# A change to a kernel

A Trainium2 kernel in Tile. Each change is traced through the code before it is run; then its result is given, and at the end why.

## The inputs

From the reference program:

~~~python
kernel_name = 'mk_sandwich_d2_jaxref_r8_2c8213'
~~~

The reference program's inputs, by name, type and shape:

~~~text
L0_attn_x: float32 [1, 1024, 256]
L0_attn_w_qkv: float32 [6144, 256]
L0_attn_w_out: float32 [256, 2048]
L0_ffn_W_up: float32 [1024, 256]
L0_ffn_W_gate: float32 [1024, 256]
L0_ffn_W_down: float32 [256, 1024]
L1_attn_Wdq: float32 [64, 256]
L1_attn_Wuq: float32 [256, 64]
L1_attn_Wdkv: float32 [64, 256]
L1_attn_Wuk: float32 [256, 64]
L1_attn_Wuv: float32 [256, 64]
L1_attn_Wo: float32 [256, 256]
L1_ffn_lut: float32 [16]
L1_ffn_gate_idx: int32 [688, 256]
L1_ffn_up_idx: int32 [688, 256]
L1_ffn_down_idx: int32 [256, 688]
~~~

## The kernel

This version passes the check below.

~~~python
import math
from contextlib import ExitStack
import concourse.bass as bass
import concourse.tile as tile
from concourse import mybir
from concourse.masks import make_causal_mask, make_identity
from concourse._compat import with_exitstack
F16 = mybir.dt.float16
BF16 = mybir.dt.bfloat16
F32 = mybir.dt.float32
I32 = mybir.dt.int32
AF = mybir.ActivationFunctionType
ALU = mybir.AluOpType
AX = mybir.AxisListType
PSUM = bass.MemoryType.PSUM
P = 128
T = 1024
NT = T // P
C = 256
H = 16
HD = 128
E0 = 1024
E1 = 688
EPS = 1e-5
XS = 16.0
WS = 256.0
QS = 8.0
QEV = QS / (XS * WS)
OWS = 1024.0
ASC = QS * OWS
LNP = 12.0 * math.log(2.0)
MSC = 1.0 / (QS * QS * 4.0)
ESC = 1.0 / (QS * QS * math.sqrt(HD))
VMS = 1024.0
G1S = 1024.0
H1S = 2.0 ** -20
D1S = 1024.0
QT = 2
GROUPS = [((h, h + 1), ((0, 4), (4, 8))) for h in range(0, 12, 2)]
GROUPS += [((12, 13, 14, 15), ((0, 2), (2, 4), (4, 6), (6, 8)))]
DB = 2
DM = 2
LEAD = 3
PRATE = 1.2
KB = 5
VB = 3
OTB = 4
PTB = 3
GB = 3
MTB = 3
AP32, APH, QP32, QPH = 3, 4, 2, 3
SLOT = 3.8
PREP0 = 60.0
PSTEP = 1.0
RATE = 1.0
HI_MOD, HI_DVE = 2, 1
POST = ((0, 2), (2, 4), (4, 6), (6, 8))
TAGS = (("m", "p"), ("m", "p"), ("m", "p"), ("m", "p", "o"))
SLOTB = 5.0
LOP = 0.75
L0ONLY = False
@with_exitstack
def sandwich(ctx, tc, x, wqk, wv, wo, wu, wg, wd, wdc, wuq, wuqn, wdqn, wukn, wuvn, wot,
             lut, eidx, sgn, out):
    nc = tc.nc
    pool = lambda c, name, bufs, **k: c.enter_context(tc.tile_pool(name=name, bufs=bufs, **k))
    cp = pool(ctx, "const", 1)
    ps = pool(ctx, "ps", 1, space=PSUM)
    wp = pool(ctx, "work", 2)
    pw = pool(ctx, "weights", 1)
    kp = pool(ctx, "kv", 1)
    proj = ExitStack()
    ap = pool(proj, "proj", 1)
    qp = None
    def bank(tag, name):
        return ps.tile([P, 512], F32, tag=tag, name=name)
    def split(hi, lo, src, scale):
        nc.scalar.activation(hi, src, AF.Copy, scale=scale)
        nc.vector.scalar_tensor_tensor(lo, src, scale, hi, ALU.mult, ALU.subtract)
    def mm(dst, pairs, start=True, stop=True):
        n = len(pairs)
        for k, (l, r) in enumerate(pairs):
            nc.tensor.matmul(dst, l, r, start=start and k == 0, stop=stop and k == n - 1)
    def ln_stats(srcs, name):
        n = len(srcs)
        mv = wp.tile([P, n, 2], F32, tag="mv", name=f"mv_{name}")
        for i, s in enumerate(srcs):
            st = wp.tile([P, 6], F32, tag="bst", bufs=4, name=f"st_{name}_{i}")
            nc.vector.bn_stats(st, s)
            nc.vector.bn_aggr(mv[:, i, :], st)
        v = wp.tile([P, n], F32, tag="lnv", name=f"v_{name}")
        nc.vector.tensor_scalar(v, mv[:, :, 1], EPS, None, ALU.add)
        y = wp.tile([P, n], F32, tag="lny", name=f"y_{name}")
        nc.vector.tensor_scalar(y.bitcast(I32), v.bitcast(I32), -0.5, float(0x5F3759DF), ALU.mult, ALU.add)
        t = wp.tile([P, n], F32, tag="lnt", name=f"t_{name}")
        for _ in range(3):
            nc.vector.tensor_tensor(t, y, y, ALU.mult)
            nc.vector.scalar_tensor_tensor(t, t, -0.5, v, ALU.mult, ALU.mult)
            nc.vector.scalar_tensor_tensor(y, t, 1.5, y, ALU.add, ALU.mult)
        m = wp.tile([P, n], F32, tag="lnm", name=f"m_{name}")
        nc.vector.scalar_tensor_tensor(m, mv[:, :, 0], -1.0, y, ALU.mult, ALU.mult)
        return y, m
    def ln_apply(dst, src, y, m, i, eng):
        eng.tensor_scalar(dst, src, y[:, i:i + 1], m[:, i:i + 1], ALU.mult, ALU.add)
    def norm_T(src, n, name, tag, hi=None, lo=None, full=None):
        y, m = ln_stats([src[:, i, :] for i in range(n)], name)
        xn = wp.tile([P, n, C], F32, tag="xn", bufs=1, name=f"xn_{name}")
        for i in range(n):
            ln_apply(xn[:, i, :], src[:, i, :], y, m, i, nc.gpsimd if i % 2 else nc.vector)
        pt = bank(tag, f"xt_{name}")
        for ct in range(2):
            for i in range(n):
                nc.tensor.transpose(pt[:, (ct * n + i) * P:(ct * n + i + 1) * P], xn[:, i, ct * P:(ct + 1) * P], ident)
        pv = pt[:, :2 * n * P].rearrange("p (c t) -> p c t", c=2)
        if full is not None:
            nc.scalar.copy(full, pv)
        else:
            split(hi, lo, pv, XS)
    def residual(xc, src, n, name):
        y, m = ln_stats([src(i) for i in range(n)], name)
        for i in range(n):
            r = wp.tile([P, C], F32, tag="res", bufs=1, name=f"r_{name}_{i}")
            ln_apply(r, src(i), y, m, i, nc.gpsimd)
            nc.gpsimd.tensor_tensor(xc[:, i, :], xc[:, i, :], r, ALU.add)
    def softmax_tile(s, n, w, hw, scale, sums, name, hi_dve):
        nb = wp.tile([P, n], F32, tag="nb", bufs=4, name=f"nb{name}")
        if n == 1:
            sv = s[:, :w]
        else:
            sv = s[:, :n * hw].rearrange("p (n k) -> p n k", n=n)[:, :, :w]
        nc.vector.tensor_reduce(nb, sv, AX.X, ALU.max, negate=True)
        nc.vector.tensor_scalar(nb, nb, scale, LNP, ALU.mult, ALU.add)
        rp, pb, hb = (ap, AP32, APH) if qp is None else (qp, QP32, QPH)
        p32 = rp.tile([P, n * w], F32, tag="p32", bufs=pb, name=f"p{name}")
        for u in range(n):
            nc.scalar.activation(p32[:, u * w:(u + 1) * w], s[:, u * hw:u * hw + w], AF.Exp,
                                 bias=nb[:, u:u + 1], scale=scale, accum_out=sums[u])
        ph = rp.tile([P, 2, n * w], F16, tag="phl", bufs=hb, name=f"ph{name}")
        if hi_dve:
            nc.vector.tensor_copy(ph[:, 0, :], p32)
        else:
            nc.scalar.copy(ph[:, 0, :], p32)
        c = n * w if qp is None else int(n * w * LOP) // 64 * 64
        nc.gpsimd.tensor_tensor(ph[:, 1, :c], p32[:, :c], ph[:, 0, :c], ALU.subtract)
        if c < n * w:
            nc.vector.tensor_tensor(ph[:, 1, c:], p32[:, c:], ph[:, 0, c:], ALU.subtract)
        return ph.rearrange("p a k -> p (a k)")
    ident = cp.tile([P, P], F32, name="ident")
    make_identity(nc, ident)
    acc = cp.tile([P, NT, C], F32, name="acc")
    xTh = ap.tile([P, 2, T], F16, name="xTh")
    xTl = ap.tile([P, 2, T], F16, name="xTl")
    for t0 in range(0, NT, 2):
        xc = ap.tile([P, 2, C], F32, tag="lf", bufs=2, name=f"xi{t0}")
        for i in range(2):
            (nc.sync, nc.scalar)[i].dma_start(out=xc[:, i, :], in_=x[(t0 + i) * P:(t0 + i + 1) * P, :])
        sl = slice(t0 * P, (t0 + 2) * P)
        norm_T(xc, 2, f"l0{t0}", "mp"[t0 // 2 % 2], xTh[:, :, sl], xTl[:, :, sl])
    wsp, kts, qts, vts, ots, wos, raws = {}, {}, {}, {}, {}, {}, {}
    pairs, sums, pos, rbs = {}, {}, {}, {}
    def w_load(kind, a):
        if kind in "qk":
            t = ap.tile([P, 2, P], F32, tag="wqkr", bufs=2, name=f"wr{kind}{a}")
            nc.sync.dma_start(out=t, in_=wqk[a[0], :, "qk".index(kind)])
        else:
            t = ap.tile([P, 2, C], F32, tag="wraw", bufs=1, name=f"wr{kind}{a}")
            nc.sync.dma_start(out=t, in_=(wv if kind == "v" else wo)[a[0]])
        raws[kind, a] = t
    def w_split(kind, a):
        if kind in "qk":
            t = ap.tile([P, 2, 2, P], F16, tag="wqks", bufs=2, name=f"ws{kind}{a}")
        elif kind == "v":
            t = ap.tile([P, 2, 2, C], F16, tag="wvs", name=f"ws{kind}{a}")
        else:
            t = kp.tile([P, 2, 2, C], F16, tag="wos", bufs=2, name=f"ws{kind}{a}")
        split(t[:, 0], t[:, 1], raws.pop((kind, a)), OWS if kind == "o" else WS)
        wsp[kind, a] = t
    def qk_piece(kind, a, store, n, d0, c0, w):
        key = a if kind == "q" else a[0]
        if key not in store:
            store[key] = (ap if kind == "q" else kp).tile([P, 2, n], F16, tag=kind, bufs=KB if kind == "k" else 2,
                                                          name=f"{kind}{a}")
        dst, ws = store[key], wsp[kind, a]
        pq = bank("p", f"p{kind}{a}_{d0}")
        mm(pq[:, :w], [(ws[:, i, ct, :], b[:, ct, c0:c0 + w])
                       for i, b in ((0, xTh), (0, xTl), (1, xTh)) for ct in range(2)])
        split(dst[:, 0, d0:d0 + w], dst[:, 1, d0:d0 + w], pq[:, :w], QEV)
        if kind == "q" and a[0] in LATE:
            nc.sync.dma_start(out=qd[a[0] - LATE[0], :, :, c0:c0 + w], in_=dst[:, :, d0:d0 + w])
    def q_load(h, t0, nt):
        qts[h, t0, 1] = kp.tile([P, 2, nt * P], F16, tag="qb", bufs=3, name=f"ql{h}_{t0}")
        nc.sync.dma_start(out=qts[h, t0, 1], in_=qd[h - LATE[0], :, :, t0 * P:(t0 + nt) * P])
    def v_piece(g, i):
        if g not in vts:
            vts[g] = kp.tile([P, 2, NT, C], F16, tag="v", bufs=VB, name=f"v{g}")
        ws, vt = wsp["v", (g,)], vts[g]
        pv = bank("p", f"pv{g}_{i}")
        for j in range(2):
            mm(pv[:, j * C:(j + 1) * C], [(b[:, ct, (i + j) * P:(i + j + 1) * P], ws[:, a, ct, :])
                                          for a, b in ((0, xTh), (1, xTh), (0, xTl)) for ct in range(2)])
        pvv = pv.rearrange("p (i c) -> p i c", i=2)
        split(vt[:, 0, i:i + 2, :], vt[:, 1, i:i + 2, :], pvv, QEV)
    def stage_a(h, t0, i, pk, pi, pn):
        nm = f"{h}_{i}"
        if pi == 0:
            pairs[pk] = wp.tile([P, 2 * NT, pn * P], F16, tag="pT", bufs=PTB, name=f"pT{nm}")
            sums[pk] = wp.tile([P, pn], F32, tag="sm", bufs=6, name=f"sm{nm}")
        pT, sm, qt, kt = pairs[pk], sums[pk], qts[(h, t0, 1) if h in LATE else (h, t0)], kts[h]
        qs = slice((i - t0) * P, (i - t0 + 1) * P)
        s = ps.tile([P, T], F32, tag="s", bufs=2, name=f"s{nm}")
        for a, b in ((0, 0), (0, 1), (1, 0)):
            for j in range(2):
                js = slice(j * 512, (j + 1) * 512)
                nc.tensor.matmul(s[:, js], qt[:, a, qs], kt[:, b, js],
                                 start=(a == 0 and b == 0), stop=(a == 1))
        ph = softmax_tile(s, 1, T, T, ESC, [sm[:, pi:pi + 1]], nm, False)
        nc.sync.dma_start_transpose(out=pT[:, :, pi * P:(pi + 1) * P], in_=ph)
    def stage_b0(pk, n):
        ri = wp.tile([P, n], F32, tag="ri", bufs=3, name=f"ri{pk}")
        nc.vector.reciprocal(ri, sums.pop(pk))
        pr = bank("p", f"pr{pk}")
        for i in range(n):
            nc.tensor.transpose(pr[:, i * P:(i + 1) * P], ri[:, i:i + 1].to_broadcast([P, P]), ident)
        rbs[pk] = wp.tile([P, n * P], F32, tag="rb", name=f"rb{pk}")
        nc.scalar.copy(rbs[pk], pr[:, :n * P])
    def stage_b1(h, pk, n, part):
        if part == 0:
            pos[pk] = bank("o", f"po{pk}")
        vt, pT, po = vts[h // 2], pairs[pk], pos[pk]
        hc = (h % 2) * HD
        kbs = range(part * NT // n, (part + 1) * NT // n)
        mm(po[:, :n * P], [(vt[:, a, kb, hc:hc + HD], pT[:, b * NT + kb, :])
                           for kb in kbs for a, b in ((0, 0), (0, 1), (1, 0))], part == 0, part == n - 1)
    def stage_b2(h, t0, i0, pk, n, nt):
        if i0 == t0:
            ots[h, t0] = kp.tile([P, 2, nt * P], F16, tag="ot", bufs=OTB, name=f"ot{h}_{t0}")
        ot = ots[h, t0]
        o32 = wp.tile([P, n * P], F32, tag="o32", name=f"o32{pk}")
        nc.vector.tensor_tensor(o32, pos.pop(pk)[:, :n * P], rbs.pop(pk), ALU.mult)
        os_ = slice((i0 - t0) * P, (i0 - t0 + n) * P)
        nc.scalar.copy(ot[:, 0, os_], o32)
        nc.gpsimd.tensor_tensor(ot[:, 1, os_], o32, ot[:, 0, os_], ALU.subtract)
    def out_proj(heads, t0, t1, i, first):
        n = min(2, t1 - i)
        pa = bank("m", f"pa{heads[0]}_{i}")
        for u in range(n):
            qs = slice((i + u - t0) * P, (i + u - t0 + 1) * P)
            mm(pa[:, u * C:(u + 1) * C], [(ots[h, t0][:, a, qs], wsp["o", (h // 2,)][:, b, h % 2, :])
                                          for h in heads for a, b in ((0, 0), (0, 1), (1, 0))])
        dst = acc[:, i:i + n, :].rearrange("p u c -> p (u c)")
        if first:
            nc.scalar.activation(dst, pa[:, :n * C], AF.Copy, scale=1.0 / ASC)
        else:
            nc.vector.scalar_tensor_tensor(dst, pa[:, :n * C], 1.0 / ASC, dst, ALU.mult, ALU.add)
    mk = mv_ = None
    prep_done = []
    ev = []
    chunk_at = {}
    def at(slot, f, *a):
        ev.append((slot, len(ev), f, a))
    LATE = GROUPS[-1][0]
    dp = pool(ctx, "dram", 1, space=bass.MemoryType.DRAM)
    qd = dp.tile([len(LATE), P, 2, T], F16, name="qd")
    need = []
    u = pk = 0
    for gi, (heads, chunks) in enumerate(GROUPS):
        if gi < len(GROUPS) - 1:
            order = [(h, c, [c] if h == heads[-1] else []) for h in heads for c in chunks]
        else:
            order = [(h, c, [c] if h == heads[-1] else []) for c in chunks for h in heads]
        for h, (t0, t1), done in order:
            nt = t1 - t0
            if True:
                if t0 == 0:
                    if h % 2 == 0:
                        need += [(u + DB + 1, v_piece, "v", (h // 2,), (h // 2, i)) for i in range(0, NT, 2)]
                    need += [(u, qk_piece, "k", (h,), ("k", (h,), kts, T, j, j, 512)) for j in (0, 512)]
                if h not in LATE:
                    need.append((u, qk_piece, "q", (h, t0), ("q", (h, t0), qts, nt * P, 0, t0 * P, nt * P)))
                else:
                    if t0 == 0:
                        need += [(u - 2, qk_piece, "q", (h, j), ("q", (h, j), qts, 512, 0, j * P, 512)) for j in (0, 4)]
                    at(u - 2.5, q_load, h, t0, nt)
                for i0 in range(t0, t1, QT):
                    n = min(QT, t1 - i0)
                    for pi in range(n):
                        at(u + pi, stage_a, h, t0, i0 + pi, pk, pi, n)
                        at(u + n + DB + pi + 0.4, stage_b1, h, pk, n, pi)
                    at(u + n + DB + 0.3, stage_b0, pk, n)
                    at(u + n + DB + n - 0.2, stage_b2, h, t0, i0, pk, n, nt)
                    pk += 1
                    u += n
            for k, i in enumerate(range(t0, t1, 2) if done else ()):
                for hs in [heads[j:j + 4] for j in range(0, len(heads), 4)]:
                    at(u + DB + 3 + k + 0.6, out_proj, hs, t0, t1, i, gi == 0)
            chunk_at[t0] = u + DB + 5
    last = 1e9
    wfirst = {}
    for d, f, kind, key, a in sorted(need, key=lambda t: -t[0]):
        last = min(d - LEAD, last - 1.0 / PRATE)
        at(last, f, *a)
        wfirst[kind, key] = last
    for (kind, key), sl in list(wfirst.items()):
        if kind == "v":
            wfirst["o", key] = sl + 10
    for (kind, key), sl in wfirst.items():
        at(sl - 4, w_load, kind, key)
        at(sl - 1.5, w_split, kind, key)
    proj_end = max(e[0] for e in ev if e[2] in (qk_piece, v_piece, w_split))
    ub = 12 * NT
    def clock(slot):
        return slot * SLOT + max(0, slot - ub) * (SLOTB - SLOT)
    def l0_stream():
        nonlocal qp, mk, mv_
        t = -1e9
        for slot, _, f, a in sorted(ev, key=lambda e: e[:2]):
            if clock(slot) > t:
                t = clock(slot)
                yield t
            if slot > proj_end and qp is None:
                while not prep_done:
                    yield t
                proj.close()
                qp = pool(ctx, "post", 1)
                mk = qp.tile([P, 8, T], F16, name="mk")
                mv_ = qp.tile([P, NT, H, 2, 16], F16, name="mvv")
            f(*a)
    tq = {}
    gwd = dp.tile([6, P, 2, 768], F16, name="gwd")
    E = {}
    def prep_stream(t):
        yield t
        sg = E["sg"] = cp.tile([P, 4], F32, name="sg")
        nc.sync.dma_start(out=sg, in_=sgn)
        ones = cp.tile([P, P], F32, name="ones")
        nc.gpsimd.memset(ones, 1.0)
        E["idb"] = cp.tile([P, P], BF16, name="idb")
        make_identity(nc, E["idb"])
        E["cmask"] = cp.tile([P, P], BF16, name="cmask")
        make_causal_mask(nc, E["cmask"], -1e30)
        yield t
        ab = cp.tile([P, 3, 4], F32, name="ab")
        wsrc = {"u": wu, "g": wg, "d": wd}
        def raw_load(nm, j, k):
            raw = ap.tile([P, 512], F32, tag="praw", bufs=2, name=f"r{k}{nm}{j}")
            nc.sync.dma_start(out=raw, in_=wsrc[nm][:, j * 512:(j + 1) * 512])
            return raw
        for k, nm in enumerate("ugd"):
            for j in range(4):
                raw = raw_load(nm, j, "a")
                nc.scalar.activation(raw, raw, AF.Abs, accum_out=ab[:, k, j:j + 1])
                t += 3 * PSTEP
                yield t
        asum = cp.tile([P, 3], F32, name="asum")
        nc.vector.tensor_reduce(asum, ab, AX.X, ALU.add)
        pa = bank("m", "pabs")
        nc.tensor.matmul(pa[:, :3], ones, asum, start=True, stop=True)
        tsc = cp.tile([P, 3], F32, name="tsc")
        nc.vector.tensor_scalar(tsc, pa[:, :3], 1.0 / (E0 * C), 1e-8, ALU.mult, ALU.add)
        thr = cp.tile([P, 2, 3], F32, name="thr")
        nc.vector.tensor_scalar(thr[:, 0, :], tsc, 0.5, None, ALU.mult)
        nc.vector.tensor_scalar(thr[:, 1, :], tsc, -0.5, None, ALU.mult)
        E["tanh"] = cp.tile([P, 1], F32, name="tanh_s")
        nc.vector.tensor_scalar(E["tanh"], tsc[:, 0:1], 0.5 / XS, None, ALU.mult)
        ysc = E["ysc"] = cp.tile([P, 1], F32, name="ysc")
        nc.vector.tensor_tensor(ysc, tsc[:, 0:1], tsc[:, 1:2], ALU.mult)
        nc.vector.tensor_tensor(ysc, ysc, tsc[:, 2:3], ALU.mult)
        for k, nm in enumerate("ugd"):
            tq[nm] = pw.tile([P, 2048], F16, name=f"tq{nm}")
            for j in range(4):
                sl = slice(j * 512, (j + 1) * 512)
                raw = raw_load(nm, j, "q")
                ng = ap.tile([P, 512], F16, tag="png", name=f"ng{nm}{j}")
                nc.vector.tensor_scalar(ng, raw, thr[:, 1, k:k + 1], None, ALU.is_lt)
                nc.vector.scalar_tensor_tensor(tq[nm][:, sl], raw, thr[:, 0, k:k + 1], ng, ALU.is_gt, ALU.subtract)
                t += 3 * PSTEP
                yield t
        wdcs = E["wdcs"] = pw.tile([P, 2, P], F32, name="wdcs")
        nc.sync.dma_start(out=wdcs, in_=wdc)
        qkw = E["qkw"] = pw.tile([P, T], F32, name="qkw")
        nc.sync.dma_start(out=qkw[64:128, :], in_=wuq)
        nat = ap.tile([P, 3, 2, 64], F32, tag="praw", bufs=2, name="nat")
        for j, src in enumerate((wuqn, wukn, wuvn)):
            nc.sync.dma_start(out=nat[:, j], in_=src)
        wots = ap.tile([P, 2, C], F32, tag="praw", bufs=2, name="wots")
        nc.sync.dma_start(out=wots, in_=wot)
        wdqs = ap.tile([64, C], F32, tag="png", name="wdqs")
        nc.sync.dma_start(out=wdqs, in_=wdqn)
        t += 3 * PSTEP
        yield t
        pg = bank("m", "pg")
        mm(pg[:64, :64], [(nat[:, 0, j, :], nat[:, 1, j, :]) for j in range(2)])
        gs = ap.tile([64, 64], F32, tag="pix", name="gs")
        nc.vector.tensor_copy(gs, pg[:64, :64])
        t += PSTEP
        yield t
        pve = bank("m", "pve")
        mm(pve[:64, :C], [(nat[:, 2, j, :], wots[:, j, :]) for j in range(2)])
        vef = E["vef"] = pw.tile([64, C], F32, name="vef")
        nc.vector.tensor_copy(vef, pve[:64, :C])
        t += PSTEP
        yield t
        pke = bank("m", "pke")
        nc.tensor.matmul(pke[:64, :C], gs, wdqs, start=True, stop=True)
        kview = qkw[:64, :].rearrange("p (h f d) -> p h f d", h=H, f=4)
        pview = pke[:64, :C].rearrange("p (h d) -> p h d", h=H)
        for f in range(4):
            nc.vector.tensor_copy(kview[:, :, f, :], pview)
        t += PSTEP
        yield t
        lt = cp.tile([P, 16], F32, name="lt")
        nc.sync.dma_start(out=lt, in_=lut)
        ltv = lt.rearrange("p (a b) -> p a b", b=2)
        ltd = cp.tile([P, 8], F32, name="ltd")
        nc.vector.tensor_tensor(ltd, ltv[:, :, 1], ltv[:, :, 0], ALU.subtract)
        for e in range(6):
            st = ap.tile([P, 2, 768], F16, tag="pst", name=f"gs{e}")
            for c0 in range(0, 768, 256):
                sl = slice(c0, c0 + 256)
                ix = ap.tile([P, 256], I32, tag="pix", name=f"ix{e}_{c0}")
                nc.sync.dma_start(out=ix, in_=eidx[:, e, sl])
                bits = ap.tile([P, 4, 256], I32, tag="pbits", name=f"bits{e}_{c0}")
                for b in range(4):
                    nc.vector.tensor_scalar(bits[:, b, :], ix, 1 << b, None, ALU.bitwise_and)
                lf = ap.tile([P, 4, 256], F32, tag="lf", bufs=2, name=f"lf{e}_{c0}")
                stk = []
                for j in range(8):
                    d = len(stk)
                    nc.gpsimd.tensor_scalar(lf[:, d, :], bits[:, 0, :], ltd[:, j:j + 1], ltv[:, j, 0:1],
                                            ALU.mult, ALU.add)
                    stk.append(1)
                    while len(stk) > 1 and stk[-1] == stk[-2]:
                        d = len(stk) - 1
                        nc.vector.copy_predicated(lf[:, d - 1, :], bits[:, stk.pop(), :], lf[:, d, :])
                        stk[-1] += 1
                    if j % 2:
                        t += 2 * PSTEP
                        yield t
                split(st[:, 0, sl], st[:, 1, sl], lf[:, 0, :], G1S if c0 < 512 else D1S)
            nc.sync.dma_start(out=gwd[e], in_=st)
        prep_done.append(1)
    def glu(nm, tag, ne, grp, rows, ta, tb, td, tscale, hscale, yscale, n, t0):
        w = n * P
        hh = None
        for e in range(ne):
            r = rows(e)
            if e % grp == 0:
                hh = qp.tile([P, 2, grp, w], F16, tag="hh", name=f"hh{nm}_{e}")
            pu = bank(tag(), f"pu{nm}_{e}")
            mm(pu[:r, :w], ta(e))
            mm(pu[:r, w:2 * w], tb(e))
            t = qp.tile([P, w], F32, tag="ft", name=f"ft{nm}_{e}")
            nc.scalar.activation(t[:r], pu[:r, :w], AF.Tanh, scale=tscale if isinstance(tscale, float) else tscale[:r])
            h32 = qp.tile([P, w], F32, tag="fh", name=f"fh{nm}_{e}")
            nc.vector.scalar_tensor_tensor(h32[:r], t[:r], 1.0, pu[:r, :w], ALU.add, ALU.mult)
            nc.vector.scalar_tensor_tensor(h32[:r], h32[:r], hscale, pu[:r, w:2 * w], ALU.mult, ALU.mult)
            nc.scalar.copy(hh[:r, 0, e % grp, :], h32[:r])
            nc.gpsimd.tensor_tensor(hh[:r, 1, e % grp, :], h32[:r], hh[:r, 0, e % grp, :], ALU.subtract)
            yield 1.5
            if e % grp == grp - 1:
                py = bank(tag(), f"py{nm}_{e}")
                for i in range(n):
                    mm(py[:, i * C:(i + 1) * C],
                       [p for k in range(e - grp + 1, e + 1) for p in td(k, hh[:rows(k), :, k % grp, i * P:(i + 1) * P])])
                dst = acc[:, t0:t0 + n, :].rearrange("p n c -> p (n c)")
                if e < grp:
                    nc.scalar.activation(dst, py[:, :n * C], AF.Copy, scale=yscale)
                else:
                    nc.vector.scalar_tensor_tensor(dst, py[:, :n * C], yscale, dst, ALU.mult, ALU.add)
                yield 2
    def norm_split(xc, n, nm, tag):
        xh = qp.tile([P, 2, n * P], F16, tag="xh", name=f"xh{nm}")
        xl = qp.tile([P, 2, n * P], F16, tag="xl", name=f"xl{nm}")
        norm_T(xc, n, nm, tag(), xh, xl)
        return xh, xl
    def ffn0(xc, t0, n, tag):
        xh, xl = norm_split(xc, n, f"f0{t0}", tag)
        yield 4
        wv_ = {k: tq[k].rearrange("p (c e) -> p c e", c=2) for k in "ug"}
        tm = lambda k: lambda e: [(wv_[k][:, ct, e * P:(e + 1) * P], b[:, ct, :]) for ct in range(2) for b in (xh, xl)]
        wd_ = tq["d"].rearrange("p (e c) -> p e c", e=8)
        td = lambda e, h: [(h[:, a, :], wd_[:, e, :]) for a in range(2)]
        yield from glu(f"f0{t0}", tag, 8, 4, lambda e: P, tm("u"), tm("g"), td, E["tanh"], 1.0 / (2 * XS * XS),
                       E["ysc"], n, t0)
    def ffn1(xc, t0, n, tag):
        gwt = {}
        def load(e):
            gwt[e] = qp.tile([P, 2, 768], F16, tag="gw", bufs=GB, name=f"gw{t0}_{e}")
            nc.sync.dma_start(out=gwt[e], in_=gwd[e])
        load(0)
        load(1)
        xh, xl = norm_split(xc, n, f"f1{t0}", tag)
        yield 4
        rows = lambda e: min(P, E1 - e * P)
        def tm(c):
            def terms(e):
                if c == 0 and e + 2 < 6 and e + 2 not in gwt:
                    load(e + 2)
                return [(gwt[e][:, a, c + ct * P:c + ct * P + rows(e)], b[:, ct, :])
                        for a, b in ((0, xh), (0, xl), (1, xh)) for ct in range(2)]
            return terms
        td = lambda e, h: [(h[:, a, :], gwt[e][:rows(e), b, 512:768]) for a, b in ((0, 0), (0, 1), (1, 0))]
        yield from glu(f"f1{t0}", tag, 6, 2, rows, tm(0), tm(256), td, 0.5 / (XS * G1S), H1S,
                       0.5 / (XS * XS * G1S * G1S * H1S * D1S), n, t0)
    kv_done = set()
    hcount = [0]
    def stack(dst, src, col, nm):
        w = src.shape[-1]
        sg = E["sg"]
        a = qp.tile([P, 256], F16, tag="sa", bufs=2, name=f"sa{nm}")
        nc.scalar.activation(a[:, :w], src, AF.Copy, scale=sg[:, col:col + 1])
        nc.vector.scalar_tensor_tensor(dst, src, sg[:, col + 1:col + 2], a[:, :w], ALU.mult, ALU.add)
    def mla(xc, t0, n, tag):
        w = n * P
        xf = qp.tile([P, 2, w], F32, tag="xf", name=f"xf{t0}")
        norm_T(xc, n, f"m{t0}", tag(), full=xf)
        yield 4
        pc = bank(tag(), f"pc{t0}")
        mm(pc[:, :w], [(E["wdcs"][:, ct, :], xf[:, ct, :]) for ct in range(2)])
        cq = qp.tile([P, w], F32, tag="cq", name=f"cq{t0}")
        nc.scalar.copy(cq, pc[:, :w])
        yield 1.5
        mq = qp.tile([P, 8, w], F16, tag="mq", name=f"mq{t0}")
        for j in range(8):
            wj = E["qkw"][:, j * P:(j + 1) * P]
            pk = bank(tag(), f"pk{t0}_{j}")
            nc.tensor.matmul(pk[:, :w], wj[:64], cq[:64, :], start=True, stop=True)
            stack(mk[:, j, t0 * P:t0 * P + w], pk[:, :w], 0, f"k{t0}_{j}")
            pq = bank(tag(), f"pmq{t0}_{j}")
            lastq = nc.tensor.matmul(pq[:, :w], wj[64:], cq[64:, :], start=True, stop=True)
            stack(mq[:, j, :], pq[:, :w], 2, f"q{t0}_{j}")
            yield 1.5
        pv = bank(tag(), f"pmv{t0}")
        for i in range(n):
            nc.tensor.matmul(pv[:, i * C:(i + 1) * C], cq[:64, i * P:(i + 1) * P], E["vef"], start=True, stop=True)
        for i in range(n):
            pvv = pv[:, i * C:(i + 1) * C].rearrange("p (h d) -> p h d", h=H)
            split(mv_[:, t0 + i, :, 0, :], mv_[:, t0 + i, :, 1, :], pvv, VMS)
        kv_done.add(t0)
        yield 2
        while any(c0 not in kv_done for c0, _ in POST if c0 < t0):
            yield 1
        tiles = []
        for ti in range(t0, t0 + n):
            nh = {1: 8, 2: 4, 3: 2, 4: 2}.get(ti + 1, 1)
            tiles += [(ti, nh, h0) for h0 in range(0, H, nh)]
        pend, pys, sms = [], {}, {}
        def second(ti, nh, hs, pT):
            if ti not in pys:
                pys[ti] = bank("y", f"pmy{ti}")
            py = pys[ti]
            nk = nh * (ti + 1)
            for u, h in enumerate(hs):
                for kb in range(ti + 1):
                    b = u * (ti + 1) + kb
                    nc.tensor.matmul(py[:, h * 32:h * 32 + 32], pT[:, b, :],
                                     mv_[:, kb, h].rearrange("p a d -> p (a d)"), start=(kb == 0), stop=False)
                    nc.tensor.matmul(py[:, h * 32:h * 32 + 16], pT[:, nk + b, :], mv_[:, kb, h, 0, :],
                                     start=False, stop=(kb == ti))
            if hs[-1] == H - 1:
                sm = sms[ti]
                y32 = wp.tile([P, H, 16], F32, tag="res", bufs=1, name=f"my{ti}")
                nc.vector.tensor_reduce(y32, py.rearrange("p (h a d) -> p h d a", h=H, a=2), AX.X, ALU.add)
                ri = wp.tile([P, H], F32, tag="mri", name=f"mri{ti}")
                nc.vector.tensor_scalar(sm, sm, VMS, None, ALU.mult)
                nc.vector.reciprocal(ri, sm)
                nc.vector.tensor_tensor(acc[:, ti, :].rearrange("p (h d) -> p h d", h=H), y32,
                                        ri.rearrange("p (h o) -> p h o", o=1).to_broadcast([P, H, 16]), ALU.mult)
        for ti, nh, h0 in tiles:
            i = ti - t0
            kw = (ti + 1) * P
            hw = {1: 128, 2: 256, 3: 512, 4: 512}.get(ti + 1, T)
            if h0 == 0:
                sms[ti] = wp.tile([P, H], F32, tag="msm", name=f"msm{ti}")
            s = ps.tile([P, T], F32, tag="s", bufs=2, name=f"ms{ti}_{h0}")
            hs = [h0 + k for k in range(0, nh, 2)] + [h0 + k for k in range(1, nh, 2)]
            for u, h in enumerate(hs):
                r0 = (h % 2) * 64
                for c in range(0, kw, 512):
                    cw = min(512, kw - c)
                    m = nc.tensor.matmul(s[:, u * hw + c:u * hw + c + cw], mq[r0:r0 + 64, h // 2, i * P:(i + 1) * P],
                                         mk[r0:r0 + 64, h // 2, c:c + cw], start=True, stop=c + cw < kw)
                    if i == 0:
                        tc.add_manual_dep(m.ins, lastq.ins.name, mybir.DependencyInfo(
                            mybir.DependencyClass.NoSync, mybir.DependencyReason.DATA), reason="issue order")
                nc.tensor.matmul(s[:, u * hw + kw - P:u * hw + kw], E["idb"], E["cmask"], start=False, stop=True)
            hcount[0] += 1
            ph = softmax_tile(s, nh, kw, hw, MSC, [sms[ti][:, h:h + 1] for h in hs], f"m{ti}_{h0}",
                              hcount[0] % HI_MOD < HI_DVE)
            pT = qp.tile([P, 2 * nh * (ti + 1), P], F16, tag="mpT", bufs=MTB, name=f"mpT{ti}_{h0}")
            nc.sync.dma_start_transpose(out=pT, in_=ph)
            pend.append((ti, nh, hs, pT))
            if len(pend) > DM:
                second(*pend.pop(0))
            yield 2.2 * nh * (ti + 1) / 8
        for p in pend:
            second(*p)
            yield 1
    held = {}
    def acquire(k, n):
        while held.get(k, 0) >= n:
            yield 0.5
        held[k] = held.get(k, 0) + 1
    def post_stream(t, t0, t1, tags):
        yield t
        n = t1 - t0
        k = [0]
        def tag():
            k[0] += 1
            return tags[k[0] % len(tags)]
        xc = None
        def parts():
            yield from acquire("xs", 3)
            nonlocal xc
            xc = qp.tile([P, n, C], F32, tag="xs", bufs=3, name=f"xs{t0}")
            for i in range(n):
                nc.sync.dma_start(out=xc[:, i, :], in_=x[(t0 + i) * P:(t0 + i + 1) * P, :])
            residual(xc, lambda i: acc[:, t0 + i, :], n, f"a{t0}")
            yield 3
            for k, f in enumerate((ffn0, mla, ffn1)):
                yield from acquire(k % 2, 1)
                yield from f(xc, t0, n, tag)
                held[k % 2] -= 1
                residual(xc, lambda i: acc[:, t0 + i, :], n, f"{k}{t0}")
                yield 3
            for i in range(n):
                nc.sync.dma_start(out=out[(t0 + i) * P:(t0 + i + 1) * P, :], in_=xc[:, i, :])
            held["xs"] -= 1
        for d in parts():
            t += d * RATE
            yield t
    streams = [l0_stream()]
    if not L0ONLY:
        streams.append(prep_stream(PREP0))
        streams += [post_stream(clock(chunk_at[t0]), t0, t1, tags) for (t0, t1), tags in zip(POST, TAGS)]
    heap = [(-1e9, k, g) for k, g in enumerate(streams)]
    while heap:
        heap.sort(key=lambda e: e[:2])
        _, k, g = heap.pop(0)
        try:
            heap.append((next(g), k, g))
        except StopIteration:
            pass
    if L0ONLY:
        for i in range(NT):
            nc.sync.dma_start(out=out[i * P:(i + 1) * P, :], in_=acc[:, i, :])
_INS = ["x", "wqk", "wv", "wo", "wu", "wg", "wd", "wdc", "wuq", "wuqn", "wdqn", "wukn", "wuvn", "wot",
        "lut", "eidx", "sgn"]
def _layout(i):
    import numpy as np
    a = np.ascontiguousarray
    ct = lambda w: w.T.reshape(2, P, -1).transpose(1, 0, 2)
    w = i["L0_attn_w_qkv"]
    qk = w[:2 * H * HD].reshape(2, H, HD, 2, P)
    nat = lambda w: w.reshape(2, P, -1).transpose(1, 0, 2)
    ex = np.zeros((P, 6, 768), np.int32)
    for k, nm in enumerate(("gate", "up")):
        ix = np.zeros((768, C), np.int32)
        ix[:E1] = i[f"L1_ffn_{nm}_idx"]
        ex[:, :, k * 256:k * 256 + 256] = ix.reshape(6, P, 2, P).transpose(3, 0, 2, 1).reshape(P, 6, 256)
    ix = np.zeros((768, C), np.int32)
    ix[:E1] = i["L1_ffn_down_idx"].T
    ex[:, :, 512:] = ix.reshape(6, P, C).transpose(1, 0, 2)
    blk = np.arange(P) // 16 % 4
    sgn = np.empty((P, 4), np.float32)
    for c, m in ((0, blk % 2), (2, blk // 2)):
        sgn[:, c] = QS * (1 - 2 * m)
        sgn[:, c + 1] = QS * m
    wuq = i["L1_attn_Wuq"].T.reshape(64, H, 1, 16)
    d = {
        "x": i["L0_attn_x"][0],
        "wqk": qk.transpose(1, 4, 0, 3, 2),
        "wv": w[2 * H * HD:].reshape(8, 256, 2, P).transpose(0, 3, 2, 1),
        "wo": i["L0_attn_w_out"].T.reshape(8, 2, HD, C).transpose(0, 2, 1, 3),
        "wu": ct(i["L0_ffn_W_up"]).reshape(P, 2 * E0),
        "wg": ct(i["L0_ffn_W_gate"]).reshape(P, 2 * E0),
        "wd": i["L0_ffn_W_down"].T.reshape(8, P, C).transpose(1, 0, 2).reshape(P, 8 * C),
        "wdc": np.concatenate([ct(i["L1_attn_Wdkv"]), ct(i["L1_attn_Wdq"])], axis=2),
        "wuq": np.broadcast_to(wuq, (64, H, 4, 16)).reshape(64, H * 64),
        "wuqn": nat(i["L1_attn_Wuq"]),
        "wdqn": i["L1_attn_Wdq"],
        "wukn": nat(i["L1_attn_Wuk"]),
        "wuvn": nat(i["L1_attn_Wuv"]),
        "wot": nat(i["L1_attn_Wo"].T),
        "lut": np.broadcast_to(i["L1_ffn_lut"], (P, 16)),
        "eidx": ex,
        "sgn": sgn,
    }
    return {k: a(d[k]) for k in _INS}
def kernel(**inputs):
    import numpy as np
    import concourse.bacc as bacc
    from concourse.bass_utils import run_bass_kernel_spmd
    arrays = _layout({k: np.asarray(v) for k, v in inputs.items()})
    nc = bacc.Bacc("TRN2", target_bir_lowering=False, num_devices=1)
    args = [nc.dram_tensor(f"in_{k}", arrays[k].shape, mybir.dt.from_np(arrays[k].dtype),
                           kind="ExternalInput").ap() for k in _INS]
    args.append(nc.dram_tensor("out_0", (T, C), F32, kind="ExternalOutput").ap())
    with tile.TileContext(nc) as tc:
        sandwich(tc, *args)
    r = run_bass_kernel_spmd(nc, [{f"in_{k}": arrays[k] for k in _INS}], core_ids=[0])
    return r.results[0]["out_0"].reshape(1, T, C)
~~~

## The check

Each version is built for the chip and then run in the instruction-level simulator with its race detector on. The run must end, and the outputs must be finite and agree with the reference within bounds. A version can fail by a data race, a semaphore race, a deadlock, NaN or inf, wrong values, a read of memory that it has not written, or a refusal by the build. The simulator fills memory that was never written with NaN and refuses most reads of bytes that still belong to an earlier tile. Tile gives a tile its slot at its first write; tiles of one tag take their slots in the order in which the code first writes them, while other ready work may be reordered; a deadlock over slots is found when the kernel is built.

## Change 1, to the kernel above

~~~diff
--- before.py
+++ after.py
@@ -42,8 +42,8 @@
 DM = 2
 LEAD = 3
 PRATE = 1.2
-KB = 5
-VB = 3
+KB = 3
+VB = 2
 OTB = 4
 PTB = 3
 GB = 3
@@ -156,6 +156,10 @@
             (nc.sync, nc.scalar)[i].dma_start(out=xc[:, i, :], in_=x[(t0 + i) * P:(t0 + i + 1) * P, :])
         sl = slice(t0 * P, (t0 + 2) * P)
         norm_T(xc, 2, f"l0{t0}", "mp"[t0 // 2 % 2], xTh[:, :, sl], xTl[:, :, sl])
+    alt = [0]
+    def pbank(name):
+        alt[0] += 1
+        return bank("pm"[alt[0] % 2], name)
     wsp, kts, qts, vts, ots, wos, raws = {}, {}, {}, {}, {}, {}, {}
     pairs, sums, pos, rbs = {}, {}, {}, {}
     def w_load(kind, a):
@@ -178,10 +182,12 @@
     def qk_piece(kind, a, store, n, d0, c0, w):
         key = a if kind == "q" else a[0]
         if key not in store:
-            store[key] = (ap if kind == "q" else kp).tile([P, 2, n], F16, tag=kind, bufs=KB if kind == "k" else 2,
-                                                          name=f"{kind}{a}")
+            if kind == "k" and a[0] in LATE:
+                store[key] = kp.tile([P, 2, n], F16, tag="kb", bufs=len(LATE), name=f"{kind}{a}")
+            else:
+                store[key] = ap.tile([P, 2, n], F16, tag=kind, bufs=KB if kind == "k" else 2, name=f"{kind}{a}")
         dst, ws = store[key], wsp[kind, a]
-        pq = bank("p", f"p{kind}{a}_{d0}")
+        pq = pbank(f"p{kind}{a}_{d0}")
         mm(pq[:, :w], [(ws[:, i, ct, :], b[:, ct, c0:c0 + w])
                        for i, b in ((0, xTh), (0, xTl), (1, xTh)) for ct in range(2)])
         split(dst[:, 0, d0:d0 + w], dst[:, 1, d0:d0 + w], pq[:, :w], QEV)
@@ -192,9 +198,12 @@
         nc.sync.dma_start(out=qts[h, t0, 1], in_=qd[h - LATE[0], :, :, t0 * P:(t0 + nt) * P])
     def v_piece(g, i):
         if g not in vts:
-            vts[g] = kp.tile([P, 2, NT, C], F16, tag="v", bufs=VB, name=f"v{g}")
+            if 2 * g in LATE:
+                vts[g] = kp.tile([P, 2, NT, C], F16, tag="vb", bufs=len(LATE) // 2, name=f"v{g}")
+            else:
+                vts[g] = ap.tile([P, 2, NT, C], F16, tag="v", bufs=VB, name=f"v{g}")
         ws, vt = wsp["v", (g,)], vts[g]
-        pv = bank("p", f"pv{g}_{i}")
+        pv = pbank(f"pv{g}_{i}")
         for j in range(2):
             mm(pv[:, j * C:(j + 1) * C], [(b[:, ct, (i + j) * P:(i + j + 1) * P], ws[:, a, ct, :])
                                           for a, b in ((0, xTh), (1, xTh), (0, xTl)) for ct in range(2)])
@@ -218,7 +227,7 @@
     def stage_b0(pk, n):
         ri = wp.tile([P, n], F32, tag="ri", bufs=3, name=f"ri{pk}")
         nc.vector.reciprocal(ri, sums.pop(pk))
-        pr = bank("p", f"pr{pk}")
+        pr = pbank(f"pr{pk}")
         for i in range(n):
             nc.tensor.transpose(pr[:, i * P:(i + 1) * P], ri[:, i:i + 1].to_broadcast([P, P]), ident)
         rbs[pk] = wp.tile([P, n * P], F32, tag="rb", name=f"rb{pk}")
@@ -242,7 +251,7 @@
         nc.gpsimd.tensor_tensor(ot[:, 1, os_], o32, ot[:, 0, os_], ALU.subtract)
     def out_proj(heads, t0, t1, i, first):
         n = min(2, t1 - i)
-        pa = bank("m", f"pa{heads[0]}_{i}")
+        pa = pbank(f"pa{heads[0]}_{i}")
         for u in range(n):
             qs = slice((i + u - t0) * P, (i + u - t0 + 1) * P)
             mm(pa[:, u * C:(u + 1) * C], [(ots[h, t0][:, a, qs], wsp["o", (h // 2,)][:, b, h % 2, :])
@@ -426,8 +435,12 @@
                 stk = []
                 for j in range(8):
                     d = len(stk)
-                    nc.gpsimd.tensor_scalar(lf[:, d, :], bits[:, 0, :], ltd[:, j:j + 1], ltv[:, j, 0:1],
-                                            ALU.mult, ALU.add)
+                    if j % 2:
+                        nc.gpsimd.tensor_scalar(lf[:, d, :], bits[:, 0, :], ltd[:, j:j + 1], ltv[:, j, 0:1],
+                                                ALU.mult, ALU.add)
+                    else:
+                        nc.scalar.activation(lf[:, d, :], bits[:, 0, :], AF.Identity, bias=ltv[:, j, 0:1],
+                                             scale=ltd[:, j:j + 1])
                     stk.append(1)
                     while len(stk) > 1 and stk[-1] == stk[-2]:
                         d = len(stk) - 1
@@ -445,7 +458,7 @@
         for e in range(ne):
             r = rows(e)
             if e % grp == 0:
-                hh = qp.tile([P, 2, grp, w], F16, tag="hh", name=f"hh{nm}_{e}")
+                hh = qp.tile([P, 2, grp, w], F16, tag="hh", bufs=2, name=f"hh{nm}_{e}")
             pu = bank(tag(), f"pu{nm}_{e}")
             mm(pu[:r, :w], ta(e))
             mm(pu[:r, w:2 * w], tb(e))
@@ -469,8 +482,8 @@
                     nc.vector.scalar_tensor_tensor(dst, py[:, :n * C], yscale, dst, ALU.mult, ALU.add)
                 yield 2
     def norm_split(xc, n, nm, tag):
-        xh = qp.tile([P, 2, n * P], F16, tag="xh", name=f"xh{nm}")
-        xl = qp.tile([P, 2, n * P], F16, tag="xl", name=f"xl{nm}")
+        xh = qp.tile([P, 2, n * P], F16, tag="xh", bufs=2, name=f"xh{nm}")
+        xl = qp.tile([P, 2, n * P], F16, tag="xl", bufs=2, name=f"xl{nm}")
         norm_T(xc, n, nm, tag(), xh, xl)
         return xh, xl
     def ffn0(xc, t0, n, tag):
@@ -512,15 +525,15 @@
         nc.vector.scalar_tensor_tensor(dst, src, sg[:, col + 1:col + 2], a[:, :w], ALU.mult, ALU.add)
     def mla(xc, t0, n, tag):
         w = n * P
-        xf = qp.tile([P, 2, w], F32, tag="xf", name=f"xf{t0}")
+        xf = qp.tile([P, 2, w], F32, tag="xf", bufs=2, name=f"xf{t0}")
         norm_T(xc, n, f"m{t0}", tag(), full=xf)
         yield 4
         pc = bank(tag(), f"pc{t0}")
         mm(pc[:, :w], [(E["wdcs"][:, ct, :], xf[:, ct, :]) for ct in range(2)])
-        cq = qp.tile([P, w], F32, tag="cq", name=f"cq{t0}")
+        cq = qp.tile([P, w], F32, tag="cq", bufs=2, name=f"cq{t0}")
         nc.scalar.copy(cq, pc[:, :w])
         yield 1.5
-        mq = qp.tile([P, 8, w], F16, tag="mq", name=f"mq{t0}")
+        mq = qp.tile([P, 8, w], F16, tag="mq", bufs=2, name=f"mq{t0}")
         for j in range(8):
             wj = E["qkw"][:, j * P:(j + 1) * P]
             pk = bank(tag(), f"pk{t0}_{j}")
@@ -618,7 +631,7 @@
             residual(xc, lambda i: acc[:, t0 + i, :], n, f"a{t0}")
             yield 3
             for k, f in enumerate((ffn0, mla, ffn1)):
-                yield from acquire(k % 2, 1)
+                yield from acquire(k % 2, 2)
                 yield from f(xc, t0, n, tag)
                 held[k % 2] -= 1
                 residual(xc, lambda i: acc[:, t0 + i, :], n, f"{k}{t0}")
~~~

### Trace

1. The diff in order.
- `KB = 3`, `VB = 2`: slot counts of tags `k` and `v`.
- `pbank`: a PSUM bank alternating between tags `m` and `p`.
- `qk_piece`, `v_piece`: k and v of heads 12..15 go to `kb` (4 slots) and `vb` (2 slots) in `kp`; the others go to the `proj` pool.
- `stage_b0`, `out_proj`: banks from `pbank`.
- LUT: for even j, `nc.scalar.activation(..., AF.Identity, bias=, scale=)` replaces the gpsimd operation.
- `hh`, `xh`, `xl`, `xf`, `cq`, `mq`: `bufs=2`.
- `acquire(k % 2, 2)`: two streams may be in an FFN, and two in `mla`, at once. Tags `y` (1 slot), `mpT` (`MTB = 3`) and `s` (2) are untouched.

2. Do the early k and v tiles survive until used? `proj.close()` runs once `slot > proj_end`. Heads 0..11 may still have stage events after that in code order, so does `stage_a` or `stage_b1` touch a closed pool? Demands are sorted by slot and packed 1/1.2 apart backwards. The last late pieces are k(15) at u=102 (deadline 99) and v(7) at about u+3=105 minus 3. In the last group the first chunk visits heads 12, 13, 14, 15 at u = 96, 98, 100, 102. So `proj_end` is at or just under 99 or 100. The last `stage_b1` of head 11 comes at 94+2+2+1.4 = 99.4. The v need of group 7 is registered for h=14 at u=100+3, minus 3: 100, and its pieces share that deadline, the last at 100. Since 99.4 < 100, all early k/v reads precede the close. This closes.

3. Space, before the close, in bytes per partition. const: 8192+512+512+256+256+about 352 = 10080. work: pT 24576, xn 2048, rb 2048, o32 2048, res 1024, small about 1120 = 32864. weights: 12288+1024+4096+1024 = 18432. kv: kb 16384, vb 16384, wos 4096, qb 3072, ot 8192 = 48128. proj: xT 8192, lf 8192, wqkr 2048, wraw 2048, wqks 2048, wvs 2048, k 12288, v 16384, q 4096, p32 12288, phl 16384, praw 4096, png 1024, pst 3072, pix 1024, pbits 4096 = 99328. Total 208832. The Trainium skill's SBUF page gives about 208 KiB usable, so it fits by about 4,000.

4. After the close, `post` holds mk 16384, mvv 8192, p32 8192, phl 12288, hh 8192, ft and fh 2048, xh and xl 4096, gw 9216, sa 1024, xf 4096, cq 2048, mq 8192, mpT 12288, xs 6144 = 102400. With 109504 for the other pools that is 211904, under about 212,800 by about 900. It fits narrowly.

5. The ScalarE operation: `func(scale * in + bias)` with [P,1] pointers, input int32 0 or 1 from `bits[:, 0, :]`. It yields lut[2j] or lut[2j+1] as before. Output is fp32 SBUF. The first-level `lf` writes alternate engines on tracked tiles, so dependencies are tracked. No fault.

6. PSUM: m, p, o, y one bank each, `s` two slots of two banks: 8 banks. `pbank` adds no tag. Each `pbank` tile is filled and evacuated within one function, so no bank is held across yields.

7. Now two `mla` streams. `second` does `pys[ti] = bank("y", ...)` and keeps that single slot until `hs[-1] == H - 1`, all heads of ti. Its operands `pT` come from `mpT` with 3 slots. Question: can a later stream fill `mpT` with tiles whose `second` waits for `y`, while the owner of `y` still needs `mpT`? Formerly limit 1 on key 1 kept `mla` to one stream. The code order must be computed.

8. Start times. `chunk_at[t0] = u + DB + 5` with u = 104, 112, 120, 128 after the last group's chunks: slots 111, 119, 127, 135. `clock` gives slope 3.8+1.2 = 5 past 96: 439.8, 479.8, 519.8, 559.8.
Costs: 3, then ffn0 4+8·1.5+2·2 = 20, then 3, so `mla` starts at +26. Its projection part is 4+1.5+12+2 = 19.5.
- Chunk 0: mla 465.8, tiles 4.4+8.8, pend 2, ends 500.5; ffn1 503.5 to 522.5.
- Chunk 1: mla 505.8, tiles from 525.3, 13.2+17.6+2, ends 558.1; ffn1 561.1 to 580.1.
- Chunk 2: mla 545.8, overlapping only chunk 1's end; tiles 565.3. ti=4 is 16·1.375 = 22, to 587.3; ti=5 is 16·1.65 = 26.4, to 613.7.
- Chunk 3: start 559.8; `xs` has room, since chunk 0 finishes at 525.5. ffn0 at 562.8 finds key 0 held once (chunk 1's ffn1), which 2 now allows. mla at 585.8 finds key 1 held once by chunk 2, also allowed. Tiles start at 605.3; `kv_done` already has 0, 2, 4.

9. So chunk 2 (A, ti=5) and chunk 3 (B, ti=6) interleave. A emits tile j at 587.3+1.65j: A11 605.45, A12 607.1, A13 608.75, A14 610.4, A15 612.05. B emits at 605.3+1.925j: B0 605.3, B1 607.225, B2 609.15, B3 611.075. The `mpT` first writes in code order are: A10, B0, A11, A12, B1, A13, B2, A14, B3, A15.
`pmy5` was created at A2; `pmy6` is created by `second(B0)` at 609.15.

10. Run the slots. `second(B0)` needs the `y` slot, freed only after `second(A15)` and the reduce of `pmy5`. B0 therefore keeps its `mpT` slot. A11 and A12 pass, freed by their own `second` calls, which write the already open `pmy5`. B1 takes a second slot permanently. A13 takes the third; `second(A13)` can run early out of order and free it. B2 is next in tag order and takes it. Now B0, B1 and B2 fill all three.
A14 needs one of them. Release of B0 needs `second(B0)`, which needs `y`, which needs `second(A15)`, which needs A15's `mpT` slot, which comes after A14's. This is a cycle.

11. Can reordering break it? Only if A14 or A15 took a slot ahead of B2, but tiles of one tag are first written in code order. Could timing drift alter the interleaving? The times are fixed by the generator's own arithmetic, and three B tiles precede A15 by 2.9 units, so rounding does not matter. The order of `y` is also fixed: `pmy5` before `pmy6`.

12. Other doubled places: `glu` holds `hh` across yields, two users with two slots; `gw` with GB=3 is shared by two ffn1 streams only if they overlap, and chunk 2's ffn1 starts after 618. Nothing earlier stops the build.

13. Ranking: space fits, operands are legal, and the cycle among `mpT` and `y` follows from fixed code order. The forecast is a deadlock over slots, found when the kernel is built.

Verdict before the run: it deadlocks (chance of passing: 5 in 100).

### Result

The version deadlocked.

~~~text
DeadlockException: Deadlock detected!
Tile gw4_3_11396 (needed by I-11397, InstDMACopy from kernel.py::502) is waiting for a slot of tag 'gw' of pool 'post' (bufs=3); all of that tag's slots are held by gw4_0_11246, gw4_1_11248, gw4_2_11374.
Tile pmy6_11002 (needed by I-11003, InstMatmult from kernel.py::569) is waiting for a slot of tag 'y' of pool 'ps' (bufs=1); all of that tag's slots are held by pmy5_10558.
Tile mpT5_14_11030 (needed by I-11031, InstDmaTransposeAnt from kernel.py::604) is waiting for a slot of tag 'mpT' of pool 'post' (bufs=3); all of that tag's slots are held by mpT6_0_10889, mpT6_1_10958, mpT6_2_11000.
Tile phm6_4_11109 (needed by I-11110, InstTensorCopy from kernel.py::142) is waiting for a slot of tag 'phl' of pool 'post' (bufs=3); all of that tag's slots are held by phm5_14_11026, phm5_15_11082, phm6_3_11053.
Tile pm6_6_11224 (needed by I-11225, InstActivation from kernel.py::136) is waiting for a slot of tag 'p32' of pool 'post' (bufs=2); all of that tag's slots are held by pm6_4_11107, pm6_5_11166.
Tile ms6_8_11314 (needed by I-11315, InstMatmult from kernel.py::594) is waiting for a slot of tag 's' of pool 'ps' (bufs=2); all of that tag's slots are held by ms6_6_11217, ms6_7_11285.
If the tiles on a line above must be live at the same time, raise bufs= for their tag or give some of them another tag.
  line 712, in kernel: with tile.TileContext(nc) as tc:
~~~

## Trying a fix

Steps 9 and 10 found this: `pmy6` waits for `pmy5`'s `y` slot, and `mpT5_14` for the three `mpT` slots of `mpT6_0`, `mpT6_1` and `mpT6_2`. The raised `acquire` limit sets it off; `mla` needs one holder again, while the FFNs may keep two.

~~~diff
--- before.py
+++ after.py
@@ -632,5 +632,5 @@
             yield 3
             for k, f in enumerate((ffn0, mla, ffn1)):
-                yield from acquire(k % 2, 2)
+                yield from acquire(k % 2, 2 - k % 2)
                 yield from f(xc, t0, n, tag)
                 held[k % 2] -= 1
~~~

Key 1 admits one `mla`, which flushes `pend` before release, so no later chunk's tile enters `mpT` ahead of its last ones. Two FFNs still fit two slots of `hh`, `xh` and `xl`. Two `ffn1` streams would strain `gw`, but serial `mla` runs outlast the 19 units of `ffn1` and keep them apart. Slots and bytes do not grow; the narrow margin of about 900 bytes and the unproven early part remain the risk, and a pass is likely. Chance of passing: 88 in 100.

The patched version passed the check.

The run confirms that with `mla` serial the slots can be ordered, though it was not run on a chip. The patch cures the fault but orders more than needed. It gives up the overlap of two streams in the projection part of `mla` in code order; two FFNs may still run. A separate hold from before `for ti, nh, h0 in tiles:` until after the loop over `pend` would be narrower.

## Why change 1 failed

The rule, stated with the check, is that tiles of one tag are first written in the order in which the code writes them. A tile loop may therefore not fill a shared tag while its own release waits on another loop that still needs that tag.

In the passing kernel above, `acquire(k % 2, 1)` protected these lines: one `mla` ran at a time and made its pending `second` calls before the next began.

On a chip. The build stops while the instructions are being ordered, so no program exists and nothing reaches a chip.

The trace in hindsight. The forecast was right, and steps 7 to 10 decided it.

Step 2 is false twice. "u+3=105 minus 3" should be 103 minus 3, as the step itself later has it. "`proj_end` is at or just under 99 or 100" misses that `w_split` counts: the pieces are placed backwards, and the last of v(7) to be placed, `i = 6`, lands earliest, at 97.5, so the matching `o` entry is 107.5 and its split 106, which is `proj_end`. The conclusion stands, since the last `stage_b1` of head 11 is at 99.4.

The space totals of steps 3 and 4 recount the same. The patched version changes no tile size or slot count and passed, which agrees with their conclusion that the pools fit, though it does not confirm the exact totals.

To carry over. When a limit on concurrent generator streams is raised, list every tag the streams share whose tile lives across yields; here `y` and `mpT` are the two that close the cycle. Then run the interleaved first writes to see whether one stream's tiles can fill a tag while waiting for a slot the other holds.
